# A change to a kernel

A Trainium2 kernel in raw Bass. Each change is traced through the code before it is run; then its result is given, and at the end why.

## The inputs

From the reference program:

~~~python
kernel_name = 'mk_flamingo_gated_d4_seqx_r4_5fc337'
~~~

The reference program's inputs, by name, type and shape:

~~~text
x: float32 [4, 512, 512]
ctx_512: float32 [4, 512, 128]
g_xattn: float32 [4]
g_ffn: float32 [4]
L0_xattn_W_k: float32 [128, 128]
L0_xattn_b_k: float32 [128]
L0_xattn_ln_gamma: float32 [512]
L0_xattn_ln_beta: float32 [512]
L0_ffn_W_syn: float32 [2048, 512]
L0_ffn_b_syn: float32 [2048]
L0_ffn_W_out: float32 [512, 2048]
L0_ffn_b_out: float32 [512]
L0_ffn_gamma: float32 [512]
L0_ffn_beta: float32 [512]
L1_xattn_Wq: float32 [128, 128]
L1_xattn_Wk: float32 [128, 128]
L1_xattn_gamma_raw: float32 []
L1_ffn_weight: float32 [512, 512]
L1_ffn_scale_weight: float32 [512]
L1_ffn_bias: float32 [512]
L2_xattn_Wq: float32 [2048, 512]
L2_xattn_w_kc_q: float32 [16, 128, 384]
L2_xattn_w_kc_kv: float32 [16, 128, 128]
L2_xattn_W_qr: float32 [16, 384, 64]
L2_xattn_W_kr: float32 [16, 128, 64]
L2_xattn_Wo: float32 [512, 2048]
L2_ffn_select_weight: float32 [8, 512, 8]
L2_ffn_select_mean_diff: float32 [8, 512]
L2_ffn_imp_center: float32 [8]
L2_ffn_imp_slope: float32 [8]
L2_ffn_lora_update: float32 [8, 512, 8]
L2_ffn_lora_degen: float32 [8, 512, 8]
L2_ffn_bias_w: float32 [8, 512]
L2_ffn_debias_w: float32 [8, 512]
L3_xattn_Wq: float32 [512, 512]
L3_xattn_Wkv_expand: float32 [1024, 128]
L3_xattn_Wout: float32 [512, 512]
L3_ffn_gate_w: float32 [2, 512]
L3_ffn_w_gate: float32 [2, 2048, 512]
L3_ffn_w_up: float32 [2, 2048, 512]
L3_ffn_w_down: float32 [2, 512, 2048]
~~~

## The kernel

This version passes the check below. Parts that the changes do not touch are left out, as marked.

~~~python
import math
from contextlib import ExitStack
import numpy as np
import concourse.bass as bass
# ... lines 5 to 10 stand in the diff
P = 128
B, S, D, DC = 4, 512, 512, 128
TILES = B * S // P
TB = S // P
C = D // P
HID = 2048
HC = HID // P
A_WORDS = 3 * B * S + 3 * DC + 1 + 11 * S + 32
BANK = 512
LN_EPS = 1e-5
class InOrder:
    def __init__(self, eng, sem):
        self.eng, self.sem, self.base, self.n = eng, sem, 0, 0
# ... lines 24 to 27 left out
    def later(self, instruction):
        self.n += 1
        instruction.then_inc(self.sem, 1)
    def enter(self, i, per):
        outer = (self.base, self.n)
        self.base, self.n = self.base + self.n + i * per, 0
        return outer
    def leave(self, outer, turns, per):
        assert self.n == per, f"{self.sem}: {self.n} steps a turn, not {per}"
        self.base, self.n = outer[0], outer[1] + turns * per
def program(nc, inp, out, stages=8):
    ctx = ExitStack()
    with ctx:
        sems = {}
        def sem(name):
            if name not in sems:
                sems[name] = ctx.enter_context(nc.semaphore(name))
            return sems[name]
# ... lines 46 to 52 stand in the diff
        minus_half = sb("minus_half", [P, TB])
        xn = sb("xn", [P, TB, D])
        xT_hi = sb("xT_hi", [P, C, S], F32R)
        xT_lo = sb("xT_lo", [P, C, S], F32R)
        ln_stats = sb("ln_stats", [P, TB, 6])
        ln_mv = sb("ln_mv", [P, TB, 2])
        ln_var = sb("ln_var", [P, TB])
        ln_rstd = sb("ln_rstd", [P, TB])
        def mm3(pe, o, l_hi, l_lo, r_hi, r_lo, start, stop):
            pe.matmul(o, l_hi, r_hi, start=start, stop=False)
            pe.matmul(o, l_hi, r_lo, start=False, stop=False)
            return pe.matmul(o, l_lo, r_hi, start=False, stop=stop)
        def plain(eng):
            eng.sem_inc(sem("plain"), 1)
        def end_stage(eng, n):
            eng.drain().then_inc(sem("stage_done"), 1)
# ... lines 69 to 75 stand in the diff
            for j in range(TB):
                (k.later if j < TB - 1 else k)(dve.bn_aggr(ln_mv[:, j, :], ln_stats[:, j, :]))
            dve.tensor_scalar(ln_var[:, :], ln_mv[:, :, 1], LN_EPS, None, ALU.add).then_inc(sem("ln_var"), 1)
            dve.wait_ge(sem("ln_rstd"), ln_turn(s, i) + 1)
            for j in range(TB):
                dve.tensor_scalar(xn[:, j, :], X[:, i * TB + j, :], ln_mv[:, j, 0:1], ln_rstd[:, j:j + 1],
                                  ALU.subtract, ALU.mult).then_inc(sem("ln_xn"), 1)
            dve.wait_ge(sem("ln_xn"), TB * (ln_turn(s, i) + 1))
            for j in range(TB):
                dve.wait_ge(sem("ln_xT_hi"), TB * ln_turn(s, i) + j + 1)
                q = slice(j * P, (j + 1) * P)
                dve.tensor_tensor(xT_lo[:, :, q], ps[:, j, :].rearrange("p (c t) -> p c t", c=C),
                                  xT_hi[:, :, q].bitcast(F32), ALU.subtract).then_inc(sem("ln_xT"), 1)
            dve.wait_ge(sem("ln_xT"), TB * (ln_turn(s, i) + 1))
        def norm_pool(pool, s, i):
            pool.wait_ge(sem("ln_var"), ln_turn(s, i) + 1)
            pool.tensor_tensor(ln_rstd[:, :], ln_var[:, :], minus_half[:, :], ALU.pow).then_inc(sem("ln_rstd"), 1)
        def norm_tensor(pe, s, i):
            for j in range(TB):
                pe.wait_ge(sem("ln_xn"), TB * ln_turn(s, i) + j + 1)
                for c in range(C):
                    t = pe.transpose(ps[:, j, c * P:(c + 1) * P], xn[:, j, c * P:(c + 1) * P], ident[:, :])
                t.then_inc(sem("ln_xT_ps"), 1)
            pe.wait_ge(sem("ln_xT"), TB * (ln_turn(s, i) + 1))
        def norm_scalar(act, s, i):
            for j in range(TB):
                act.wait_ge(sem("ln_xT_ps"), TB * ln_turn(s, i) + j + 1)
                act.activation(xT_hi[:, :, j * P:(j + 1) * P], ps[:, j, :].rearrange("p (c t) -> p c t", c=C),
                               ACT.Copy).then_inc(sem("ln_xT_hi"), 1)
# ... lines 105 to 262 left out
        g_diag = m("g_diag", [P, TB, P])
        stack["G"].close()
# ... lines 265 to 285 stand in the diff
            sp.dma_start(tg[:, 0:4], inp["g_xattn"].partition_broadcast(P)).then_inc(sem("tg_in"), 16)
            sp.dma_start(tg[:, 4:8], inp["g_ffn"].partition_broadcast(P)).then_inc(sem("tg_in"), 16)
            for dst, src in ((a_ctxT[:, :], inp["ctxT"]), (a_wk[:, :], inp["l0_wkT"]), (a_bk[:, :], inp["l0_bk"]),
                             (a_gamma[:, :], inp["l0_gamma"].partition_broadcast(P)),
                             (a_beta[:, :], inp["l0_beta"].partition_broadcast(P))):
                sp.dma_start(dst, src).then_inc(sem("a_in"), 16)
# ... lines 292 to 317 left out
                    sp.wait_ge(sem("e_blob_used"), n + 1)
# ... lines 319 to 336 left out
                    sp.wait_ge(sem("e_ctx_used"), i + 1)
# ... lines 338 to 352 left out
            if stages > 6:
                sp.wait_ge(sem("stage_done"), 24)
                for n, src in enumerate(("l3_wqT", "l3_woT", "l3_wkvT")):
                    sp.wait_ge(sem("g_raw_used"), n)
                    dst = g_w[:, :, :] if n < 2 else g_w[:, 0:2, :].rearrange("p a n -> p (a n)")
                    sp.dma_start(dst, inp[src]).then_inc(sem("g_in"), 16)
                with sp.Fori(0, B) as i:
                    sp.wait_ge(sem("g_ctx_used"), i + 1)
# ... lines 361 to 376 stand in the diff
            k(pool.memset(ident[:, :], 0.0))
            k(pool.memset(ones[:, :], 1.0))
            k(pool.memset(minus_half[:, :], -0.5))
            pool.affine_select(out=ident[:, :], in_=ident[:, :], compare_op=ALU.not_equal, fill=1.0, base=0,
                               pattern=[[-1, P]], channel_multiplier=1).then_inc(sem("consts"), 1)
# ... lines 382 to 387 left out
            if stages > 1:
                with pool.Fori(0, B) as i:
# ... lines 390 to 392 left out
                    k.leave(o, B, 1 + SEARCH_POOL_STEPS * ROUNDS)
                    for j in range(TB):
# ... lines 395 to 401 stand in the diff
                        pool.affine_select(out=g_mask[:, :], in_=g_mask[:, :], compare_op=ALU.is_ge, fill=NEG, base=0,
# ... lines 403 to 416 stand in the diff
            act.activation(tg[:, :], tg[:, :], ACT.Tanh).then_inc(sem("tg"), 1)
            act.wait_ge(sem("a_in"), 80)
            act.activation(a_ctx_hi[:, :], a_ctxT[:, :], ACT.Copy).then_inc(sem("weights_hi"), 1)
            act.activation(a_wk_hi[:, :], a_wk[:, :], ACT.Copy).then_inc(sem("weights_hi"), 1)
            with act.Fori(0, B) as i:
# ... lines 422 to 431 left out
                for j in range(TB):
                    act.wait_ge(sem("a_max"), i * TB + j + 1)
                    act.activation(a_sim[:, j % 2, :], a_sim[:, j % 2, :], ACT.Exp, bias=a_st[:, j % 2, 9:10],
                                   accum_out=a_st[:, j % 2, 10:11]).then_inc(sem("a_exp"), 1)
# ... lines 436 to 451 left out
                act.activation(c_ctx_hi[:, :], c_ctxT[:, :], ACT.Copy).then_inc(sem("weights_hi"), 1)
                act.activation(c_w_hi[:, :, :], c_w[:, :, :], ACT.Copy).then_inc(sem("weights_hi"), 1)
# ... lines 454 to 469 left out
                act.activation(d_w_hi[:, :, :], d_w[:, :, :], ACT.Copy).then_inc(sem("weights_hi"), 1)
# ... lines 471 to 528 left out
                act.activation(f_w_hi[:, :, :], f_w[:, :, :], ACT.Copy).then_inc(sem("weights_hi"), 1)
                act.activation(f_d_hi[:, :], f_d[:, :], ACT.Copy).then_inc(sem("weights_hi"), 1)
                with act.Fori(0, B) as i:
                    norm_scalar(act, "f", i)
                    act.wait_ge(sem("ln_xn"), TB * (ln_turn("f", i) + 1))
# ... lines 534 to 541 left out
            if stages > 6:
                for n, dst in enumerate((g_wq_hi, g_wo_hi)):
                    act.wait_ge(sem("g_in"), 16 * (n + 1))
                    act.activation(dst[:, :, :], g_w[:, :, :], ACT.Copy).then_inc(sem("weights_hi"), 1)
                act.wait_ge(sem("g_in"), 48)
                act.activation(g_wkv_hi[:, :], g_w[:, 0:2, :].rearrange("p a n -> p (a n)"), ACT.Copy).then_inc(sem("weights_hi"), 1)
                act.wait_ge(sem("g_mask"), 1)
                act.activation(g_mask_r[:, :], g_mask[:, :], ACT.Copy).then_inc(sem("weights_hi"), 1)
                act.activation(g_ident_r[:, :], ident[:, :], ACT.Copy).then_inc(sem("weights_hi"), 1)
# ... lines 551 to 557 left out
                def g_exp_scalar(h, hh):
                    for t in range(TB):
                        act.wait_ge(sem("score_max"), h * TB + t + 1)
                        act.activation(g_p[:, t, 0:(t + 1) * P], ps[:, t, 0:(t + 1) * P], ACT.Exp, bias=g_st[:, hh % 2, t:t + 1],
                                       accum_out=g_st[:, hh % 2, 4 + t:5 + t]).then_inc(sem("exp"), 1)
# ... lines 563 to 577 left out
                with act.Fori(0, B) as i:
# ... lines 579 to 581 left out
                    for m_ in range(C):
                        act.wait_ge(sem("g_q_ps"), i * C + m_ + 1)
                        act.activation(g_qT[:, m_, :], ps[:, 2 + m_ % 2, :], ACT.Copy, scale=G_SCALE).then_inc(sem("g_q"), 1)
                        act.wait_ge(sem("g_k_ps"), i * C + m_ + 1)
                        act.activation(g_kT[:, m_, :], ps[:, 4 + m_ % 2, :], ACT.Copy).then_inc(sem("g_k"), 1)
# ... lines 587 to 590 left out
                    with act.Fori(0, C - 1) as g:
                        g_heads_scalar(i * C + g, g, False)
# ... lines 593 to 634 stand in the diff
            k = InOrder(dve, sem("dve_steps"))
            dve.wait_ge(sem("consts"), 1)
            dve.wait_ge(sem("tg"), 1)
            dve.wait_ge(sem("weights_hi"), HI_BEFORE["a"] + 2)
            k(dve.tensor_tensor(a_ctx_lo[:, :], a_ctxT[:, :], a_ctx_hi[:, :].bitcast(F32), ALU.subtract))
            dve.tensor_tensor(a_wk_lo[:, :], a_wk[:, :], a_wk_hi[:, :].bitcast(F32), ALU.subtract).then_inc(sem("weights"), 1)
            dve.wait_ge(sem("weights"), READY["a"])
            with dve.Fori(0, B) as i:
                per = 2 * TB + TB * 9
# ... lines 644 to 702 left out
                dve.sem_inc(sem("weights"), 1)
# ... lines 704 to 755 left out
                dve.wait_ge(sem("weights_hi"), HI_BEFORE["c"] + 2)
                k(dve.tensor_tensor(c_ctx_lo[:, :], c_ctxT[:, :], c_ctx_hi[:, :].bitcast(F32), ALU.subtract))
                dve.tensor_tensor(c_w_lo[:, :, :], c_w[:, :, :], c_w_hi[:, :, :].bitcast(F32), ALU.subtract).then_inc(sem("weights"), 1)
# ... lines 759 to 801 left out
                dve.wait_ge(sem("weights_hi"), HI_BEFORE["d"] + 1)
                dve.tensor_tensor(d_w_lo[:, :, :], d_w[:, :, :], d_w_hi[:, :, :].bitcast(F32), ALU.subtract).then_inc(sem("weights"), 1)
# ... lines 804 to 818 left out
                dve.memset(e_zero[:, :].bitcast(F32), 0.0).then_inc(sem("zeros"), 1)
# ... lines 820 to 858 left out
                                              ALU.subtract).then_inc(sem("e_mg"), 1)
                            dve.tensor_tensor(g_[1], ps[:, 2, :], g_[0].bitcast(F32), ALU.subtract).then_inc(sem("e_mg"), 1)
                        dve.wait_ge(sem("e_wkr_hi"), 2 * i + v + 1)
                        dve.wait_ge(sem("e_mg"), 4 * (2 * i + v + 1) + 1)
# ... lines 863 to 865 left out
                        dve.sem_inc(sem("e_blob_used"), 1)
# ... lines 867 to 877 left out
                    dve.sem_inc(sem("e_ctx_used"), 1)
# ... lines 879 to 906 left out
                dve.wait_ge(sem("weights_hi"), HI_BEFORE["f"] + 2)
                k(dve.tensor_tensor(f_w_lo[:, :, :], f_w[:, :, :], f_w_hi[:, :, :].bitcast(F32), ALU.subtract))
                k(dve.tensor_tensor(f_d_lo[:, :], f_d[:, :], f_d_hi[:, :].bitcast(F32), ALU.subtract))
                dve.tensor_tensor(f_q[:, :, :], f_q[:, :, :], f_w[:, :, :], ALU.mult).then_inc(sem("weights"), 1)
# ... lines 911 to 965 left out
            if stages > 6:
                for n, (dst, hi) in enumerate(((g_wq_lo, g_wq_hi), (g_wo_lo, g_wo_hi))):
                    dve.wait_ge(sem("weights_hi"), HI_BEFORE["g"] + n + 1)
                    dve.tensor_tensor(dst[:, :, :], g_w[:, :, :], hi[:, :, :].bitcast(F32), ALU.subtract).then_inc(sem("g_raw_used"), 1)
                dve.wait_ge(sem("weights_hi"), HI_BEFORE["g"] + 5)
                dve.tensor_tensor(g_wkv_lo[:, :], g_w[:, 0:2, :].rearrange("p a n -> p (a n)"), g_wkv_hi[:, :].bitcast(F32), ALU.subtract)\
                    .then_inc(sem("weights"), 1)
# ... lines 973 to 1006 left out
                with dve.Fori(0, B) as i:
                    per = 2 * TB + C * 4
# ... lines 1009 to 1011 left out
                    dve.tensor_tensor(g_ctx_lo[:, :], g_ctxT[:, :], g_ctx_hi[:, :].bitcast(F32), ALU.subtract).then_inc(sem("g_ctx_used"), 1)
# ... lines 1013 to 1018 left out
                    with dve.Fori(0, C - 1) as g:
                        o2 = k.enter(g, 4)
# ... lines 1021 to 1023 left out
                    for j in range(TB):
                        n = i * TB + j
                        dve.wait_ge(sem("y_ps"), 2 * TILES + n + 1)
                        dve.scalar_tensor_tensor(X[:, n, :], ps[:, 2 + j % 2, :], tg[:, 3:4], X[:, n, :], ALU.mult, ALU.add)\
                            .then_inc(sem("y_used"), 1)
                    dve.wait_ge(sem("y_used"), 2 * TILES + TB * (i + 1))
# ... lines 1030 to 1105 stand in the diff
            pe.wait_ge(sem("consts"), 1)
            pe.wait_ge(sem("weights"), READY["a"])
            with pe.Fori(0, B) as i:
                norm_tensor(pe, "a", i)
# ... lines 1110 to 1131 left out
                pe.wait_ge(sem("weights"), READY["b"])
# ... lines 1133 to 1169 left out
                pe.wait_ge(sem("weights"), READY["c"])
# ... lines 1171 to 1192 left out
                pe.wait_ge(sem("weights"), READY["d"])
# ... lines 1194 to 1278 left out
                            pe.wait_ge(sem("e_mg"), 2 * n + 1)
# ... lines 1280 to 1284 left out
                        pe.wait_ge(sem("e_mg"), 4 * (2 * i + v + 1) + 1)
# ... lines 1286 to 1292 left out
                    pe.wait_ge(sem("zeros"), 1)
# ... lines 1294 to 1314 left out
                pe.wait_ge(sem("weights"), READY["f"])
# ... lines 1316 to 1339 left out
            if stages > 6:
                pe.wait_ge(sem("weights"), READY["g"])
# ... lines 1342 to 1376 left out
                with pe.Fori(0, B) as i:
                    norm_tensor(pe, "g", i)
                    pe.wait_ge(sem("g_ctx_used"), i + 2)
# ... lines 1380 to 1399 left out
                    for j in range(TB):
                        if j >= 2:
                            pe.wait_ge(sem("y_used"), 2 * TILES + i * TB + j - 1)
                        q = slice(j * P, (j + 1) * P)
                        for c in range(C):
                            t = mm3(pe, ps[:, 2 + j % 2, :], xT_hi[:, c, q], xT_lo[:, c, q], g_wo_hi[:, c, :], g_wo_lo[:, c, :], c == 0, c == C - 1)
                        t.then_inc(sem("y_ps"), 1)
# ... lines 1407 to 1462 stand in the diff
READY = {stage: n + 1 for n, stage in enumerate("abcdfgh")}
E_HEADS, E_R, E_CQ = 16, 64, 384
E_CUTS = np.cumsum([0, E_CQ, 3 * E_R, D, DC, D]).tolist()
# ... lines 1466 to 1473 left out
F_N, F_K = 136, 72
G_HD = 32
# ... lines 1476 to 1481 stand in the diff
SIM_K = max(1, int(S * 0.3))
SIM1_SCALE = 1.0 / (math.sqrt(32.0) * 4)
def layout(v):
    f = np.ascontiguousarray
    def cut(a):
        return f(a.reshape(a.shape[0] // P, P, a.shape[1]).transpose(1, 0, 2))
    ctx2 = v["ctx_512"].reshape(B * S, DC)
    return {
# ... lines 1490 to 1499 left out
        **rope(),
        "ctx": f(ctx2.reshape(B, TB, P, DC).transpose(0, 2, 1, 3)),
# ... lines 1502 to 1510 stand in the diff
    sin, cos = (np.repeat(t(freqs).astype(np.float32), 2, axis=-1) for t in (np.sin, np.cos))
    sin = np.concatenate([-sin[:, :DC // 2], sin[:, DC // 2:]], 1)
    return {n: np.ascontiguousarray(t.reshape(TB, P, DC).transpose(1, 0, 2)) for n, t in (("cos", cos), ("sin", sin))}
# ... lines 1514 to 1531 left out
def experts(v):
    g, u = (v[n].reshape(2, HC, P, C, P).transpose(0, 1, 4, 3, 2).reshape(2, HC, P, D) for n in ("L3_ffn_w_gate", "L3_ffn_w_up"))
    d = v["L3_ffn_w_down"].transpose(0, 2, 1).reshape(2, HC, P, D)
    return np.ascontiguousarray(np.concatenate([g, u, d], 3)).reshape(2 * HC, P, H_BLOB)
# ... lines 1536 to 1546 left out
~~~

## The check

Each version is built for the chip and then run in the instruction-level simulator with its race detector on. The run must end, and the outputs must be finite and agree with the reference within bounds. A version can fail by a data race, a semaphore race, a deadlock, NaN or inf, wrong values, a read of memory that it has not written, or a refusal by the build. The simulator fills memory that was never written with NaN and refuses most reads of bytes that still belong to an earlier tile.

## Change 1, to the kernel above

~~~diff
--- before.py
+++ after.py
@@ -5,6 +5,7 @@
 from concourse import mybir
 F32 = mybir.dt.float32
 F32R = mybir.dt.float32r
+I32 = mybir.dt.int32
 ALU = mybir.AluOpType
 ACT = mybir.ActivationFunctionType
 AX = mybir.AxisListType
@@ -46,7 +47,8 @@
         def sb(name, shape, dt=F32, where=ctx):
             return where.enter_context(nc.sbuf_tensor(name, shape, dt))
         ps = ctx.enter_context(nc.psum_tensor("ps", [P, 8, BANK], F32))
-        X = sb("X", [P, TILES, D])
+        X_rows = sb("X_rows", [P, TILES, ROW])
+        X = X_rows[:, :, 0:D]
         tg = sb("tg", [P, 8])
         ident = sb("ident", [P, P])
         ones = sb("ones", [P, P])
@@ -69,7 +71,7 @@
             eng.wait_ge(sem("stage_done"), 4 * (n + 1))
         def ln_turn(s, i):
             return B * "abcdefgh".index(s) + i
-        def norm_vector(dve, k, s, i, X=X):
+        def norm_vector(dve, k, s, i):
             for j in range(TB):
                 (k.later if j < TB - 1 else k)(dve.bn_stats(ln_stats[:, j, :], X[:, i * TB + j, :]))
             plain(dve)
@@ -265,21 +267,31 @@
         m = mem("H")
         h_w = m("h_w", [P, 2, H_BLOB])
         h_w_hi, h_w_lo = m("h_w_hi", [P, 2, H_BLOB], F32R), m("h_w_lo", [P, 2, H_BLOB], F32R)
-        h_diag, h_gain = m("h_diag", [P, 2, S]), m("h_gain", [P, 2, S])
-        h_gw = m("h_gw", [P, C, 2])
-        h_gw_hi, h_gw_lo = m("h_gw_hi", [P, C, 2], F32R), m("h_gw_lo", [P, C, 2], F32R)
+        h_gw = m("h_gw", [P, 2, D])
+        h_junk = m("h_junk", [P, D])
+        h_before = m("h_before", [P, P])
+        h_const = m("h_const", [P, 2 * TILES + 2 * B])
+        h_stats, h_mv = m("h_stats", [P, TILES, 6]), m("h_mv", [P, TILES, 2])
+        h_r = m("h_r", [P, 8, TILES])
+        h_cum = m("h_cum", [P, 2, 32])
+        h_pos, h_id = m("h_pos", [P, TILES], I32), m("h_id", [P, TILES], I32)
+        h_slot, h_same = m("h_slot", [P, H_SLOTS + 1]), m("h_same", [P, B])
+        h_pick = m("h_pick", [P, 8])
+        h_go = m("h_go", [P, 8], I32)
+        h_extra = m("h_extra", [P, TB, ROW])
+        h_gain = m("h_gain", [P, 2, TB])
+        h_y = m("h_y", [P, TB, D])
+        h_x2_hi, h_x2_lo = m("h_x2_hi", [P, C, S], F32R), m("h_x2_lo", [P, C, S], F32R)
         h_sg = m("h_sg", [P, 2, S])
         h_h = m("h_h", [P, 2, S])
         h_h_hi, h_h_lo = m("h_h_hi", [P, 2, S], F32R), m("h_h_lo", [P, 2, S], F32R)
-        h_l = m("h_l", [P, 6, TB, 2])
-        h_s = m("h_s", [P, 4, TB])
-        h_zero = m("h_zero", [P, S], F32R)
+        h_xT = [(xT_hi, xT_lo), (h_x2_hi, h_x2_lo)]
+        h_sorted = nc.dram_tensor("h_sorted", (B * S, ROW), F32, kind="Internal").ap()
         stack["H"].close()
         block = ctx.enter_context(nc.Block())
         @block.sync
         def _(sp):
-            for name in ("e_blob_used", "e_blob_used", "e_ctx_used", "e_g_used0", "e_g_used1", "g_ctx_used", "h_gu_used", "h_gu_used", "h_d_used", "h_d_used",
-                         "h_down", "h_down", "h_gu_ps", "h_gu_ps", "h_h", "h_h", "e_mg", "e_pair_kept0", "e_pair_kept1"):
+            for name in ("e_blob_used", "e_blob_used", "e_ctx_used", "e_g_used0", "e_g_used1", "g_ctx_used", "e_mg", "e_pair_kept0", "e_pair_kept1"):
                 sp.sem_inc(sem(name), 1)
             sp.sem_inc(sem("qk_ps"), QK_AHEAD)
             sp.dma_start(X[:, 0:TB, :], inp["x"][:, 0:TB, :]).then_inc(sem("x_in"), 16)
@@ -361,16 +373,32 @@
                     sp.dma_start(g_ctxT[:, :], inp["ctxT"][:, bass.ts(i, S)]).then_inc(sem("g_ctx_in"), 16)
             if stages > 7:
                 sp.wait_ge(sem("stage_done"), 28)
-                sp.dma_start(h_gw[:, :, :], inp["l3_gateT"]).then_inc(sem("h_gw_in"), 16)
-                with sp.Fori(0, B) as i:
-                    with sp.Fori(0, HC) as f:
-                        for u in range(2):
-                            n = i * (2 * HC) + f * 2 + u
-                            sp.wait_ge(sem("h_gu_used"), n + 1)
-                            sp.dma_start(h_w[:, u, 0:2 * D], inp["l3_blob"][f * 2 + u, :, 0:2 * D]).then_inc(sem(f"h_gu_in{u}"), 16)
-                            sp.wait_ge(sem("h_d_used"), n + 1)
-                            sp.dma_start(h_w[:, u, 2 * D:], inp["l3_blob"][f * 2 + u, :, 2 * D:]).then_inc(sem(f"h_d_in{u}"), 16)
-            sp.wait_ge(sem("x_out"), 16 * B)
+                for e in range(2):
+                    sp.dma_start(h_gw[:, e, :], inp["l3_gate"][e].partition_broadcast(P)).then_inc(sem("h_route_in"), 16)
+                sp.dma_start(h_const[:, :], inp["route"]).then_inc(sem("h_route_in"), 16)
+                def h_load(n, chunk):
+                    u = n % 2
+                    if n >= 2:
+                        sp.wait_ge(sem("h_gu_lo"), n - 1)
+                    sp.dma_start(h_w[:, u, 0:2 * D], inp["l3_blob"][chunk, :, 0:2 * D]).then_inc(sem(f"h_gu_in{u}"), 16)
+                    if n >= 2:
+                        sp.wait_ge(sem("h_d_lo"), n - 1)
+                    sp.dma_start(h_w[:, u, 2 * D:], inp["l3_blob"][chunk, :, 2 * D:]).then_inc(sem(f"h_d_in{u}"), 16)
+                h_load(0, HC)
+                h_load(1, HC + 1)
+                blocks = h_sorted.rearrange("(b j p) d -> b p j d", b=B, p=P)
+                sp.wait_ge(sem("h_route"), 5)
+                first = [sp.value_load(h_go[0:1, b:b + 1], min_val=0, max_val=HC) for b in range(B)]
+                mixed = sp.value_load(h_go[0:1, B:B + 1], min_val=0, max_val=B - 1)
+                sp.wait_ge(sem("h_scattered"), 16 * TILES)
+                sp.dma_start(h_extra[:, :, :], blocks[mixed]).then_inc(sem("h_block_in"), 16)
+                for b in range(B):
+                    sp.wait_ge(sem("h_block_in"), 16 * (b + 1))
+                    sp.dma_start(X_rows[:, b * TB:(b + 1) * TB, :], blocks[b]).then_inc(sem("h_block_in"), 16)
+                for n in range(2, H_SLOTS * HC):
+                    s, f = n // HC, n % HC
+                    h_load(n, first[s - 1] + f if s else HC + f)
+            sp.wait_ge(sem("x_out"), 16 * TILES)
         @block.gpsimd
         def _(pool):
             k = InOrder(pool, sem("pool_steps"))
@@ -395,7 +423,7 @@
                         pool.wait_ge(sem("b_y_var"), i * TB + j + 1)
                         pool.tensor_tensor(b_st[:, 8:9], b_st[:, 7:8], minus_half[:, 0:1], ALU.pow).then_inc(sem("b_y_rstd"), 1)
                 end_stage(pool, 1)
-            for n, name in enumerate("cdefgh", 2):
+            for n, name in enumerate("cdefg", 2):
                 if stages > n:
                     if name == "g":
                         k(pool.memset(g_mask[:, :], 0.0))
@@ -403,14 +431,36 @@
                                            pattern=[[-1, P]], channel_multiplier=1).then_inc(sem("g_mask"), 1)
                     with pool.Fori(0, B) as i:
                         norm_pool(pool, name, i)
-                        if name == "h":
-                            pool.wait_ge(sem("h_y_used"), TB * (i + 1))
-                            pool.dma_start(out[:, bass.ts(i, TB), :], X[:, bass.ts(i, TB), :]).then_inc(sem("x_out"), 16)
                         if name == "c":
                             o = k.enter(i, 1 + SEARCH_POOL_STEPS * ROUNDS)
                             search_pool(pool, k, "c", i, *(c_tk[:, r, :] for r in range(6)), SIM_K, S)
                             k.leave(o, B, 1 + SEARCH_POOL_STEPS * ROUNDS)
                     end_stage(pool, n)
+            if stages > 7:
+                k(pool.memset(h_before[:, :], 1.0))
+                pool.affine_select(out=h_before[:, :], in_=h_before[:, :], compare_op=ALU.is_gt, fill=0.0, base=0,
+                                   pattern=[[1, P]], channel_multiplier=-1).then_inc(sem("h_pool"), 1)
+                pool.wait_ge(sem("h_route"), 1)
+                pool.tensor_tensor(h_r[:, 1, :], h_r[:, 0, :], minus_half[:, 0:1].broadcast_to([P, TILES]), ALU.pow).then_inc(sem("h_pool"), 1)
+                pool.wait_ge(sem("h_route"), 4)
+                for n in range(TILES):
+                    pool.indirect_dma_start(h_sorted[:, :], bass.IndirectOffsetOnAxis(h_pos[:, n:n + 1], 0), X_rows[:, n, :], None)\
+                        .then_inc(sem("h_scattered"), 16)
+                rows = out.rearrange("p c d -> (p c) d")
+                for s in range(H_SLOTS):
+                    pool.wait_ge(sem("ln_var"), ln_turn("h", s) + 1)
+                    pool.tensor_tensor(ln_rstd[:, :], ln_var[:, :], minus_half[:, :], ALU.pow).then_inc(sem("ln_rstd"), 1)
+                    if s >= 2:
+                        pool.wait_ge(sem("h_y_used"), TB * s)
+                        for t in range(TB * (s - 2), TB * (s - 1)):
+                            pool.indirect_dma_start(rows, bass.IndirectOffsetOnAxis(h_id[:, t:t + 1], 0), X_rows[:, t, 0:D], None)\
+                                .then_inc(sem("x_out"), 16)
+                for j in range(TB):
+                    pool.wait_ge(sem("h_y_used"), TB * (H_SLOTS - 1) + j + 1)
+                    t = TB * (B - 1) + j
+                    pool.indirect_dma_start(rows, bass.IndirectOffsetOnAxis(h_id[:, t:t + 1], 0), X_rows[:, t, 0:D], None)\
+                        .then_inc(sem("x_out"), 16)
+                end_stage(pool, 7)
         @block.scalar
         def _(act):
             act.wait_ge(sem("tg_in"), 32)
@@ -593,42 +643,44 @@
                     g_heads_scalar(i * C + C - 1, C - 1, True)
                 end_stage(act, 6)
             if stages > 7:
-                act.wait_ge(sem("h_gw_in"), 16)
-                act.activation(h_gw_hi[:, :, :], h_gw[:, :, :], ACT.Copy).then_inc(sem("weights_hi"), 1)
-                def h_gu_scalar(m_, u):
-                    n = 2 * m_ + u
-                    act.wait_ge(sem(f"h_gu_in{u}"), 16 * (m_ + 1))
+                def h_gu_scalar(n):
+                    u = n % 2
+                    act.wait_ge(sem(f"h_gu_in{u}"), 16 * (n // 2 + 1))
+                    if n >= 2:
+                        act.wait_ge(sem("h_gu_ps"), n - 1)
+                    act.activation(h_w_hi[:, u, 0:2 * D], h_w[:, u, 0:2 * D], ACT.Copy).then_inc(sem("h_gu_hi"), 1)
+                def h_d_scalar(n):
+                    u = n % 2
+                    act.wait_ge(sem(f"h_d_in{u}"), 16 * (n // 2 + 1))
+                    if n >= 2:
+                        act.wait_ge(sem("h_down"), n - 1)
+                    act.activation(h_w_hi[:, u, 2 * D:], h_w[:, u, 2 * D:], ACT.Copy).then_inc(sem("h_d_hi"), 1)
+                def h_hidden_scalar(n):
+                    u = n % 2
                     act.wait_ge(sem("h_gu_ps"), n + 1)
-                    act.activation(h_w_hi[:, u, 0:2 * D], h_w[:, u, 0:2 * D], ACT.Copy).then_inc(sem("h_gu_hi"), 1)
-                def h_d_scalar(m_, u):
-                    n = 2 * m_ + u
-                    act.wait_ge(sem(f"h_d_in{u}"), 16 * (m_ + 1))
-                    act.wait_ge(sem("h_down"), n + 1)
-                    act.activation(h_w_hi[:, u, 2 * D:], h_w[:, u, 2 * D:], ACT.Copy).then_inc(sem("h_d_hi"), 1)
-                def h_hidden_scalar(n, u):
-                    act.wait_ge(sem("h_gu_ps"), n + 3)
                     act.activation(h_sg[:, u, :], ps[:, u, :], ACT.Silu).then_inc(sem("h_sg"), 1)
-                    act.wait_ge(sem("h_h"), n + 3)
+                    act.wait_ge(sem("h_h"), n + 1)
                     act.activation(h_h_hi[:, u, :], h_h[:, u, :], ACT.Copy).then_inc(sem("h_h_hi"), 1)
-                with act.Fori(0, B) as i:
-                    h_gu_scalar(i * HC, 0)
-                    h_gu_scalar(i * HC, 1)
-                    h_d_scalar(i * HC, 0)
-                    norm_scalar(act, "h", i)
-                    act.wait_ge(sem("h_logit"), i + 1)
-                    act.activation(h_l[:, 2, :, :], h_l[:, 1, :, :], ACT.Exp).then_inc(sem("h_le"), 1)
-                    with act.Fori(0, HC - 1) as f:
-                        m_ = i * HC + f
-                        h_hidden_scalar(2 * m_, 0)
-                        h_gu_scalar(m_ + 1, 0)
-                        h_d_scalar(m_, 1)
-                        h_hidden_scalar(2 * m_ + 1, 1)
-                        h_gu_scalar(m_ + 1, 1)
-                        h_d_scalar(m_ + 1, 0)
-                    last = (i + 1) * HC - 1
-                    h_hidden_scalar(2 * last, 0)
-                    h_d_scalar(last, 1)
-                    h_hidden_scalar(2 * last + 1, 1)
+                def h_turned_scalar(s, j, bank):
+                    act.wait_ge(sem("ln_xT_ps"), TB * ln_turn("h", s) + j + 1)
+                    act.activation(h_xT[s % 2][0][:, :, j * P:(j + 1) * P], ps[:, bank, :].rearrange("p (c t) -> p c t", c=C), ACT.Copy)\
+                        .then_inc(sem("ln_xT_hi"), 1)
+                act.wait_ge(sem("h_route"), 2)
+                act.activation(h_r[:, 5, :], h_r[:, 4, :], ACT.Exp).then_inc(sem("h_e"), 1)
+                h_gu_scalar(0)
+                h_gu_scalar(1)
+                h_d_scalar(0)
+                for j in range(TB):
+                    h_turned_scalar(0, j, j)
+                for n in range(H_SLOTS * HC):
+                    s, f = n // HC, n % HC
+                    h_hidden_scalar(n)
+                    if H_TURN <= f < H_TURN + TB and s + 1 < H_SLOTS:
+                        h_turned_scalar(s + 1, f - H_TURN, n % 2)
+                    if n + 2 < H_SLOTS * HC:
+                        h_gu_scalar(n + 2)
+                    if n + 1 < H_SLOTS * HC:
+                        h_d_scalar(n + 1)
                 end_stage(act, 7)
         @block.vector
         def _(dve):
@@ -1030,76 +1082,132 @@
                     k.leave(o, B, per)
                 end_stage(dve, 6)
             if stages > 7:
-                dve.wait_ge(sem("weights_hi"), HI_BEFORE["h"] + 1)
-                dve.memset(h_zero[:, :].bitcast(F32), 0.0).then_inc(sem("zeros"), 1)
-                dve.tensor_tensor(h_gw_lo[:, :, :], h_gw[:, :, :], h_gw_hi[:, :, :].bitcast(F32), ALU.subtract).then_inc(sem("weights"), 1)
-                def h_gu_vector(n, u):
+                dve.wait_ge(sem("h_route_in"), 48)
+                h_idx, h_rows = h_const[:, 0:TILES], h_const[:, TILES:2 * TILES]
+                starts, numbers = h_const[:, 2 * TILES:2 * TILES + B], h_const[:, 2 * TILES + B:]
+                var, rstd, raw, d, neg, ex, s1, s0 = (h_r[:, q, :] for q in range(8))
+                k(dve.tensor_tensor(h_gw[:, 0, :], h_gw[:, 1, :], h_gw[:, 0, :], ALU.subtract))
+                k.later(dve.memset(h_cum[:, :, :], 0.0))
+                for n in range(TILES):
+                    k(dve.bn_stats(h_stats[:, n, :], X[:, n, :]))
+                    k(dve.bn_aggr(h_mv[:, n, :], h_stats[:, n, :]))
+                    k.later(dve.scalar_tensor_tensor(h_junk[:, :], X[:, n, :], h_mv[:, n, 0:1], h_gw[:, 0, :], ALU.subtract, ALU.mult,
+                                                     accum_out=raw[:, n:n + 1]))
+                dve.tensor_scalar(var, h_mv[:, :, 1], LN_EPS, None, ALU.add).then_inc(sem("h_route"), 1)
+                dve.wait_ge(sem("h_pool"), 2)
+                dve.wait_ge(k.sem, k.base + k.n)
+                k(dve.tensor_tensor(d, raw, rstd, ALU.mult))
+                dve.scalar_tensor_tensor(neg, d, -1.0, d, ALU.mult, ALU.min).then_inc(sem("h_route"), 1)
+                k(dve.tensor_scalar(s1, d, 0.0, None, ALU.is_gt))
+                k(dve.tensor_scalar(s0, s1, -1.0, 1.0, ALU.mult, ALU.add))
+                k(dve.tensor_copy(h_cum[:, 0, 8:8 + TILES], s0))
+                for q, by in enumerate((1, 2, 4, 8)):
+                    src, dst = h_cum[:, q % 2, :], h_cum[:, 1 - q % 2, :]
+                    t = dve.tensor_tensor(dst[:, 8:8 + TILES], src[:, 8:8 + TILES], src[:, 8 - by:8 - by + TILES], ALU.add)
+                    k(t) if by < 8 else t.then_inc(sem("h_route"), 1)
+                k.later(dve.tensor_tensor(h_idx, h_idx, s1, ALU.mult))
+                k.later(dve.tensor_copy(X_rows[:, :, D + 1], s1))
+                for q in (2, 3):
+                    k.later(dve.tensor_copy(X_rows[:, :, D + q], h_rows))
+                dve.wait_ge(sem("h_e"), 1)
+                k(dve.tensor_scalar(ex, ex, 1.0, None, ALU.add))
+                k(dve.reciprocal(ex, ex))
+                k(dve.tensor_scalar(X_rows[:, :, D], ex, tg[:, 7:8], None, ALU.mult))
+                dve.wait_ge(sem("h_rank_ps"), 1)
+                k.later(dve.tensor_copy(h_pick[:, 0:1], ps[:, 0, TILES:TILES + 1]))
+                dve.tensor_tensor(h_pos[:, :], h_idx, ps[:, 0, 0:TILES], ALU.add).then_inc(sem("h_route"), 1)
+                dve.wait_ge(k.sem, k.base + k.n)
+                n0, mixed = h_pick[:, 0:1], h_pick[:, 1:2]
+                k(dve.tensor_scalar(h_slot[:, 1:1 + B], starts, n0, None, ALU.is_ge))
+                k(dve.tensor_scalar(h_pick[:, 4:4 + B - 1], starts[:, 1:B], n0, None, ALU.is_le))
+                k(dve.tensor_reduce(mixed, h_pick[:, 4:4 + B - 1], AX.X, ALU.add))
+                k(dve.tensor_scalar(h_same[:, :], numbers, mixed, None, ALU.is_equal))
+                k(dve.tensor_tensor(h_pick[:, 4:4 + B], h_same[:, :], h_slot[:, 1:1 + B], ALU.mult))
+                k(dve.tensor_reduce(h_pick[:, 2:3], h_pick[:, 4:4 + B], AX.X, ALU.add))
+                k(dve.tensor_scalar(h_slot[:, 0:1], h_pick[:, 2:3], 1.0, None, ALU.add))
+                k(dve.tensor_scalar(h_go[:, 0:B], h_slot[:, 1:1 + B], float(HC), None, ALU.mult))
+                dve.tensor_copy(h_go[:, B:B + 1], mixed).then_inc(sem("h_route"), 1)
+                def h_gu_vector(n):
+                    u = n % 2
                     dve.wait_ge(sem("h_gu_hi"), n + 1)
                     dve.tensor_tensor(h_w_lo[:, u, 0:2 * D], h_w[:, u, 0:2 * D], h_w_hi[:, u, 0:2 * D].bitcast(F32), ALU.subtract)\
-                        .then_inc(sem("h_gu_used"), 1)
-                def h_d_vector(n, u):
+                        .then_inc(sem("h_gu_lo"), 1)
+                def h_d_vector(n):
+                    u = n % 2
                     dve.wait_ge(sem("h_d_hi"), n + 1)
                     dve.tensor_tensor(h_w_lo[:, u, 2 * D:], h_w[:, u, 2 * D:], h_w_hi[:, u, 2 * D:].bitcast(F32), ALU.subtract)\
-                        .then_inc(sem("h_d_used"), 1)
-                def h_hidden_vector(n, u, e):
+                        .then_inc(sem("h_d_lo"), 1)
+                def h_hidden_vector(n):
+                    u = n % 2
                     dve.wait_ge(sem("h_sg"), n + 1)
-                    k(dve.tensor_tensor(h_sg[:, u, :], ps[:, 2 + u, :], h_sg[:, u, :], ALU.mult))
-                    dve.tensor_tensor(h_h[:, u, :], h_sg[:, u, :], h_gain[:, e, :], ALU.mult).then_inc(sem("h_h"), 1)
+                    dve.tensor_tensor(h_h[:, u, :], ps[:, 2 + u, :], h_sg[:, u, :], ALU.mult).then_inc(sem("h_h"), 1)
                     dve.wait_ge(sem("h_h_hi"), n + 1)
                     dve.tensor_tensor(h_h_lo[:, u, :], h_h[:, u, :], h_h_hi[:, u, :].bitcast(F32), ALU.subtract).then_inc(sem("h_h_lo"), 1)
-                with dve.Fori(0, B) as i:
-                    per = 2 * TB + 9 + 2 * TB - 1 + 2 * HC
-                    o = k.enter(i, per)
-                    first = i * 2 * HC
-                    h_gu_vector(first, 0)
-                    h_gu_vector(first + 1, 1)
-                    h_d_vector(first, 0)
-                    norm_vector(dve, k, "h", i)
-                    dve.wait_ge(sem("h_l_ps"), i + 1)
-                    k(dve.tensor_copy(h_l[:, 0, :, :], ps[:, 0, 0:2 * TB].rearrange("p (t e) -> p t e", t=TB)))
-                    k(dve.tensor_reduce(h_s[:, 0, :], h_l[:, 0, :, :], AX.X, ALU.max))
-                    dve.tensor_tensor(h_l[:, 1, :, :], h_l[:, 0, :, :], h_s[:, 0, :].unsqueeze(2).broadcast_to([P, TB, 2]), ALU.subtract)\
-                        .then_inc(sem("h_logit"), 1)
-                    dve.wait_ge(sem("h_le"), i + 1)
-                    ee = h_l[:, 2, :, :]
-                    k(dve.tensor_reduce(h_s[:, 1, :], ee, AX.X, ALU.add))
-                    k(dve.reciprocal(h_s[:, 1, :], h_s[:, 1, :]))
-                    k(dve.tensor_tensor(h_l[:, 3, :, :], ee, h_s[:, 1, :].unsqueeze(2).broadcast_to([P, TB, 2]), ALU.mult))
-                    p0, p1 = h_l[:, 3, :, 0], h_l[:, 3, :, 1]
-                    k(dve.tensor_tensor(h_l[:, 4, :, 1], p1, p0, ALU.is_gt))
-                    k(dve.tensor_scalar(h_l[:, 4, :, 0], h_l[:, 4, :, 1], -1.0, 1.0, ALU.mult, ALU.add))
-                    k(dve.tensor_tensor(h_l[:, 5, :, :], h_l[:, 4, :, :], h_l[:, 3, :, :], ALU.mult))
-                    k(dve.tensor_scalar(h_l[:, 5, :, :], h_l[:, 5, :, :], tg[:, 7:8], None, ALU.mult))
-                    for n in range(2 * TB):
-                        e, j = n // TB, n % TB
-                        t = dve.tensor_scalar(h_diag[:, e, j * P:(j + 1) * P], ident[:, :], h_l[:, 5, j, e:e + 1], None, ALU.mult)
-                        k(t) if n < 2 * TB - 1 else t.then_inc(sem("h_diag"), 1)
-                    dve.wait_ge(sem("h_gain_ps"), i + 1)
-                    dve.tensor_copy(h_gain[:, :, :], ps[:, 2:4, :]).then_inc(sem("h_gain"), 1)
-                    dve.wait_ge(sem("h_gain"), i + 1)
-                    for e in range(2):
-                        turns = HC // 2 - e
-                        plain(dve)
-                        with dve.Fori(0, turns) as f:
-                            o2 = k.enter(f, 2)
-                            n = first + e * HC + 2 * f
-                            h_hidden_vector(n, 0, e)
-                            h_gu_vector(n + 2, 0)
-                            h_d_vector(n + 1, 1)
-                            h_hidden_vector(n + 1, 1, e)
-                            h_gu_vector(n + 3, 1)
-                            h_d_vector(n + 2, 0)
-                        k.leave(o2, turns, 2)
-                    last = first + 2 * HC - 2
-                    h_hidden_vector(last, 0, 1)
-                    h_d_vector(last + 1, 1)
-                    h_hidden_vector(last + 1, 1, 1)
-                    dve.wait_ge(sem("h_y_ps"), i + 1)
-                    for j in range(TB):
-                        n = i * TB + j
-                        dve.tensor_tensor(X[:, n, :], ps[:, 4 + j, :], X[:, n, :], ALU.add).then_inc(sem("h_y_used"), 1)
-                    dve.wait_ge(sem("h_y_used"), TB * (i + 1))
-                    k.leave(o, B, per)
+                def h_x(s):
+                    return X_rows[:, (s - 1) * TB:s * TB, :] if s else h_extra[:, :, :]
+                def h_stats_vector(s, j):
+                    if j == 0:
+                        dve.wait_ge(sem("h_block_in"), 16 * (s + 1))
+                    k(dve.bn_stats(ln_stats[:, j, :], h_x(s)[:, j, 0:D]))
+                    k(dve.bn_aggr(ln_mv[:, j, :], ln_stats[:, j, :]))
+                def h_var_vector(s):
+                    dve.tensor_scalar(ln_var[:, :], ln_mv[:, :, 1], LN_EPS, None, ALU.add).then_inc(sem("ln_var"), 1)
+                    k(dve.tensor_scalar(h_gain[:, s % 2, :], h_x(s)[:, :, D + 1], h_slot[:, s:s + 1], None, ALU.is_equal))
+                    k(dve.tensor_tensor(h_gain[:, s % 2, :], h_gain[:, s % 2, :], h_x(s)[:, :, D], ALU.mult))
+                    if s:
+                        k(dve.tensor_copy(h_id[:, (s - 1) * TB:s * TB], h_x(s)[:, :, D + 2]))
+                def h_xn_vector(s, j):
+                    if j == 0:
+                        dve.wait_ge(sem("ln_rstd"), ln_turn("h", s) + 1)
+                    dve.tensor_scalar(xn[:, j, :], h_x(s)[:, j, 0:D], ln_mv[:, j, 0:1], ln_rstd[:, j:j + 1],
+                                      ALU.subtract, ALU.mult).then_inc(sem("ln_xn"), 1)
+                def h_turned_vector(s, j, bank):
+                    hi, lo = (x[:, :, j * P:(j + 1) * P] for x in h_xT[s % 2])
+                    dve.wait_ge(sem("ln_xT_hi"), TB * ln_turn("h", s) + j + 1)
+                    dve.tensor_tensor(lo, ps[:, bank, :].rearrange("p (c t) -> p c t", c=C), hi.bitcast(F32), ALU.subtract).then_inc(sem("ln_xT"), 1)
+                def h_extra_vector(s, j):
+                    k(dve.scalar_tensor_tensor(h_x(s)[:, j, 0:D], h_y[:, j, :], h_same[:, s - 1:s], h_x(s)[:, j, 0:D], ALU.mult, ALU.add))
+                def h_out_vector(s):
+                    dve.wait_ge(sem("h_down"), HC * (s + 1))
+                    for j in range(TB):
+                        if s:
+                            dve.scalar_tensor_tensor(h_x(s)[:, j, 0:D], ps[:, 4 + j, :], h_gain[:, s % 2, j:j + 1], h_x(s)[:, j, 0:D], ALU.mult, ALU.add)\
+                                .then_inc(sem("h_y_used"), 1)
+                        else:
+                            dve.tensor_scalar(h_y[:, j, :], ps[:, 4 + j, :], h_gain[:, 0, j:j + 1], None, ALU.mult).then_inc(sem("h_y_used"), 1)
+                    dve.wait_ge(sem("h_y_used"), TB * (s + 1))
+                h_gu_vector(0)
+                h_gu_vector(1)
+                h_d_vector(0)
+                for j in range(TB):
+                    h_stats_vector(0, j)
+                h_var_vector(0)
+                for j in range(TB):
+                    h_xn_vector(0, j)
+                for j in range(TB):
+                    h_turned_vector(0, j, j)
+                for n in range(H_SLOTS * HC):
+                    s, f = n // HC, n % HC
+                    h_hidden_vector(n)
+                    if f == 0 and s:
+                        h_out_vector(s - 1)
+                    if s + 1 < H_SLOTS and H_TURN <= f < H_TURN + TB:
+                        h_turned_vector(s + 1, f - H_TURN, n % 2)
+                    if n + 2 < H_SLOTS * HC:
+                        h_gu_vector(n + 2)
+                    if n + 1 < H_SLOTS * HC:
+                        h_d_vector(n + 1)
+                    if s + 1 < H_SLOTS:
+                        if f < TB:
+                            h_stats_vector(s + 1, f)
+                        if f == TB:
+                            h_var_vector(s + 1)
+                        if f in (TB + 1, TB + 2):
+                            for j in range(2):
+                                h_xn_vector(s + 1, 2 * (f - TB - 1) + j)
+                    if s and H_TURN + TB <= f < H_TURN + 2 * TB:
+                        h_extra_vector(s, f - H_TURN - TB)
+                h_out_vector(H_SLOTS - 1)
                 end_stage(dve, 7)
         @block.tensor
         def _(pe):
@@ -1407,56 +1515,53 @@
                     pe.wait_ge(sem("y_used"), 2 * TILES + TB * (i + 1))
                 end_stage(pe, 6)
             if stages > 7:
-                pe.wait_ge(sem("weights"), READY["h"])
-                pe.wait_ge(sem("zeros"), 2)
-                def h_gate_up(n, u):
-                    pe.wait_ge(sem("h_gu_used"), n + 3)
-                    pe.wait_ge(sem("h_h"), n + 1)
+                pe.wait_ge(sem("h_pool"), 1)
+                pe.wait_ge(sem("h_route"), 3)
+                pe.matmul(ps[:, 0, 0:TILES + 2], ones[:, :], h_cum[:, 0, 7:7 + TILES + 2], start=True, stop=False)
+                pe.matmul(ps[:, 0, 0:TILES], h_before[:, :], h_r[:, 7, :], start=False, stop=True).then_inc(sem("h_rank_ps"), 1)
+                def h_turned_tensor(s, j, bank):
+                    pe.wait_ge(sem("ln_xn"), TB * ln_turn("h", s) + j + 1)
+                    for c in range(C):
+                        t = pe.transpose(ps[:, bank, c * P:(c + 1) * P], xn[:, j, c * P:(c + 1) * P], ident[:, :])
+                    t.then_inc(sem("ln_xT_ps"), 1)
+                def h_gate_up(n):
+                    s, f, u = n // HC, n % HC, n % 2
+                    if f == 0:
+                        pe.wait_ge(sem("ln_xT"), TB * ln_turn("h", s + 1))
+                    if s + 1 < H_SLOTS and H_TURN + 2 <= f < H_TURN + 2 + TB:
+                        pe.wait_ge(sem("ln_xT"), TB * ln_turn("h", s + 1) + f - H_TURN - 1)
+                    pe.wait_ge(sem("h_gu_lo"), n + 1)
+                    if n >= 2:
+                        pe.wait_ge(sem("h_h"), n - 1)
+                    hi, lo = h_xT[s % 2]
                     for w in range(2):
                         for c in range(C):
                             q = slice(w * D + c * P, w * D + (c + 1) * P)
-                            t = mm3(pe, ps[:, 2 * w + u, :], h_w_hi[:, u, q], h_w_lo[:, u, q], xT_hi[:, c, :], xT_lo[:, c, :], c == 0, c == C - 1)
+                            t = mm3(pe, ps[:, 2 * w + u, :], h_w_hi[:, u, q], h_w_lo[:, u, q], hi[:, c, :], lo[:, c, :], c == 0, c == C - 1)
                     t.then_inc(sem("h_gu_ps"), 1)
-                def h_down(n, u):
-                    pe.wait_ge(sem("h_d_used"), n + 3)
+                def h_down(n):
+                    s, f, u = n // HC, n % HC, n % 2
+                    pe.wait_ge(sem("h_d_lo"), n + 1)
                     pe.wait_ge(sem("h_h_lo"), n + 1)
+                    if f == 0 and s:
+                        pe.wait_ge(sem("h_y_used"), TB * s)
                     for j in range(TB):
                         q = slice(j * P, (j + 1) * P)
-                        for a, b in ((h_h_hi, h_w_hi), (h_h_hi, h_w_lo), (h_h_lo, h_w_hi)):
-                            t = pe.matmul(ps[:, 4 + j, :], a[:, u, q], b[:, u, 2 * D:], start=False, stop=False, skip_group_check=True)
+                        t = mm3(pe, ps[:, 4 + j, :], h_h_hi[:, u, q], h_h_lo[:, u, q], h_w_hi[:, u, 2 * D:], h_w_lo[:, u, 2 * D:], f == 0, f == HC - 1)
                     t.then_inc(sem("h_down"), 1)
-                with pe.Fori(0, B) as i:
-                    norm_tensor(pe, "h", i)
-                    for j in range(TB):
-                        q = slice(j * P, (j + 1) * P)
-                        for c in range(C):
-                            t = mm3(pe, ps[:, 0, 2 * j:2 * j + 2], xT_hi[:, c, q], xT_lo[:, c, q], h_gw_hi[:, c, :], h_gw_lo[:, c, :], c == 0, c == C - 1)
-                    t.then_inc(sem("h_l_ps"), 1)
-                    pe.wait_ge(sem("h_logit"), i + 1)
-                    for j in range(TB):
-                        pe.matmul(ps[:, 4 + j, :], h_zero[:, 0:P], h_zero[:, :], start=True, stop=False, skip_group_check=True)
-                    pe.wait_ge(sem("h_diag"), i + 1)
-                    for e in range(2):
-                        t = pe.matmul(ps[:, 2 + e, :], ones[:, :], h_diag[:, e, :], start=True, stop=True)
-                    t.then_inc(sem("h_gain_ps"), 1)
-                    pe.wait_ge(sem("h_gain"), i + 1)
-                    first = i * 2 * HC
-                    h_gate_up(first, 0)
-                    plain(pe)
-                    with pe.Fori(0, HC - 1) as f:
-                        n = first + 2 * f
-                        h_gate_up(n + 1, 1)
-                        h_down(n, 0)
-                        h_gate_up(n + 2, 0)
-                        h_down(n + 1, 1)
-                    last = first + 2 * HC - 2
-                    h_gate_up(last + 1, 1)
-                    h_down(last, 0)
-                    h_down(last + 1, 1)
-                    for j in range(TB):
-                        t = pe.matmul(ps[:, 4 + j, :], h_zero[:, 0:P], h_zero[:, :], start=False, stop=True, skip_group_check=True)
-                    t.then_inc(sem("h_y_ps"), 1)
-                    pe.wait_ge(sem("h_y_used"), TB * (i + 1))
+                for j in range(TB):
+                    if j == 0:
+                        pe.wait_ge(sem("h_route"), 4)
+                    h_turned_tensor(0, j, j)
+                h_gate_up(0)
+                for n in range(H_SLOTS * HC):
+                    s, f = n // HC, n % HC
+                    if n + 1 < H_SLOTS * HC:
+                        h_gate_up(n + 1)
+                    if s + 1 < H_SLOTS and H_TURN <= f < H_TURN + TB:
+                        pe.wait_ge(sem("h_sg"), n + 1)
+                        h_turned_tensor(s + 1, f - H_TURN, n % 2)
+                    h_down(n)
                 end_stage(pe, 7)
 NEG = -1.0e30
 HI_BEFORE = {"a": 0, "c": 2, "d": 4, "f": 5, "g": 7, "h": 12}
@@ -1476,6 +1581,8 @@
 G_HEADS_BEFORE = B * E_HEADS
 G_SCALE = float(1.0 / np.sqrt(np.float32(32)))
 H_BLOB = 3 * D
+ROW = D + 4
+H_SLOTS, H_TURN = B + 1, 7
 SYN_K = max(1, int(HID * (1.0 - 0.9)))
 ROUNDS = 26
 SEARCH_STEPS, SEARCH_POOL_STEPS = 6, 5
@@ -1502,9 +1609,13 @@
         "l2_heads": heads(v), "l2_wkr": f(v["L2_xattn_W_kr"].reshape(8, 2, DC, E_R).transpose(0, 2, 1, 3).reshape(8, DC, P)),
         **select_ffn(v, cut),
         "l3_wqT": cut(v["L3_xattn_Wq"].T), "l3_woT": cut(v["L3_xattn_Wout"].T), "l3_wkvT": f(v["L3_xattn_Wkv_expand"].T),
-        "l3_gateT": cut(v["L3_ffn_gate_w"].T), "l3_blob": experts(v),
+        "l3_gate": f(v["L3_ffn_gate_w"]), "route": route(), "l3_blob": experts(v),
         "l1_wT": cut(v["L1_ffn_weight"].T), "l1_scale": f(v["L1_ffn_scale_weight"]), "l1_bias": f(v["L1_ffn_bias"]),
     }
+def route():
+    t, c = np.meshgrid(np.arange(P), np.arange(TILES), indexing="ij")
+    blocks = np.arange(B)[None, :].repeat(P, 0)
+    return np.concatenate([B * S - 1 - (c * P + t), t * TILES + c, blocks * S, blocks], 1).astype(np.float32)
 def rope():
     inv = (1.0 / np.float32(10000.0) ** (np.arange(0, DC, 2, dtype=np.float32) / np.float32(DC))).astype(np.float32)
     freqs = np.arange(S, dtype=np.float32)[:, None] * inv[None, :]
~~~

### Trace

1. Hunks in order.
- `I32` is added. `X` becomes `X_rows[:, :, 0:D]` with ROW = 516. `norm_vector` loses its `X` parameter.
- H memory gains routing buffers, `h_extra`, `h_y`, a second xT pair and DRAM `h_sorted`. `h_zero`, `h_diag` and `h_l` go.
- Sync drops the h primings, loads gates and constants, reads `h_go` into registers, reloads sorted blocks and streams 80 chunks.
- Pool builds `h_before`, scatters 16 tiles, does five pow turns and scatters the output.
- Scalar, Vector and Tensor get unrolled loops over n = 0..79. Bank 0 holds ranks, banks 0-3 gate/up and turns, banks 4-7 down.
- Host side adds `l3_gate` and `route`.

2. Space. `X_rows` grows by 16·4·4 = 256 bytes. H sums to 36,864 for weights, 16,384 for x2, 8,256 for extra, 8,192 for y, 16,384 for sg/h and about 8.4 KB of small buffers, near 94 KB. Permanent buffers add about 60 KB, under 208 KiB. Other stages' totals stand in left-out lines.

3. Are the gate scores right? `h_gw[:,0]` becomes w1−w0. `raw` accumulates (x−mean)·(w1−w0), `d = raw*rstd`, and `neg = min(-d, d)` = −|d|. 1/(1+exp(−|d|)) is the larger probability, times `tg[:,7:8]`. `s1 = d > 0` matches the old `p1 > p0`. `h_junk` is rewritten each trip, but the next `k(bn_stats)` has `k.later` steps counted before it. `dve.wait_ge(k.sem, ...)` covers the last `raw`. `h_pool` reaches 2 only after pow, which waits for `h_route` 1 on `var`. Exp waits for 2, and Vector waits for `h_e`.

4. Prefix sum. The passes go 0→1, 1→0, 0→1, 1→0, ending in half 0. `src[8-by:...]` reaches column 0 for by = 8, zeroed in both halves. The matmul reads columns 7..24: 7 is zero, 8..23 inclusive counts, 24 zero from the memset. Output column 16 is column 23, so n0. `h_before[k,m]` is 1 for m > k, so the second matmul adds earlier partitions' counts. It has start=False after a start over 18 columns, so bits are set and it adds. Column 16 gets no matmul with stop=True. The Trainium skill says `last_mm` has no effect and a synchronised read in mid-group is allowed. `h_rank_ps` orders the read; the group check is not visible.

5. Are positions unique? Expert-0 tokens get rank r. Expert-1 tokens get 2047−g+r, or 2047 minus the expert-1 tokens before. They fill 0..n0−1 and n0..2047 once each. The DMA rule against duplicate scatter indices is kept, both inside one DMA and across the 16.

6. Scatter inputs. Columns D..D+3 are all written. `k` on column D waits for the earlier laters before `h_pos` gives `h_route` 4. Pool waits for 4. Sync waits for `h_scattered` 256 = 16·16 before reading DRAM and overwriting `X_rows`, which also closes the read side. Whether the detector resolves indirect destinations by row is not shown; actual rows are disjoint.

7. Block choice. n0 = 700: starts 512 ≤ 700 give mixed = 1; slots are 0,0,1,1. The extra gets slot 0+1 = 1, matching chunks `HC + f`. n0 = 512: mixed = 1 has slot 1, extra gets 2, and no token equals 2, so gain is zero. n0 = 0 gives mixed 0, slot 1, likewise. n0 = 2048 gives mixed 3, slot 0, extra 1 with no such tokens. Registers: first is 0 or 16, plus f up to 31; mixed 0..3. `h_route` 5 follows every `h_go` write. `h_pick` is waited on through `k.sem` before use.

8. Weight stream. `h_load(2)` waits for `h_gu_lo` 1, given by `h_gu_vector(0)`. Scalar's copy for n waits for `h_gu_ps` n−1, so gate_up(n−2) has finished with hi and lo; d waits for `h_down` n−1 likewise. Input counts are 16·(n//2+1), and only one load per half is in flight. At n = 79 no later load is asked. The removed primings, two increments on each semaphore, are gone on both sides.

9. PSUM at the start. Could transpose into bank 0 meet the `h_pick` copy? Tensor waits for `h_route` 4, then `ln_xn` 113, issued after Vector waited for `k.sem`. gate_up(0) waits for `ln_xT` 4·29 = 116, all four turns.

10. Turns, slot 0, n = 7. Tensor issues gate_up(8) on banks 0 and 2, waits for `h_sg` 8, and transposes into bank 1, whose Silu is over. gate_up(9), f = 9, waits for `ln_xT` 116+1, that turn. n = 10 uses bank 0, and gate_up(12) waits for 116+4. Formula and range 9..12 fit. gate_up(16) waits for 120.

11. The xT pair: slot s+1 writes pair (s+1)%2, last read by slot s−1, whose gate_ups precede the `h_gu_ps` that Scalar has waited for. `xn` is rewritten at f = 5,6 after all transposes of it were seen through `ln_xT_hi`. `ln_rstd` is rewritten after a new `ln_var`, which follows those same waits.

12. Cycle at a slot edge, n = 16? Tensor at trip 15 does gate_up(16), then down(15), giving `h_down` 16. Vector at trip 16 does hidden(16), then `h_out_vector(0)` waits for 16. Tensor's gate_up(17) needs `h_gu_lo` 18 from trip 15, and down(16) waits for `h_y_used` 4. Scalar's `h_d_scalar(17)` waits for `h_down` 16. No cycle. At the end, `h_down` reaches 80 = HC·5.

13. Hidden buffers. Vector writes `h_h[u]` at n after `h_sg` n+1, from gate_up(n), which stands behind down(n−2) and its `h_h_lo` wait. That also closes `h_h_hi` against Tensor's reads; matmuls complete in program order.

14. Output. `h_y` is written at slot 1, f = 0, and waited on. `h_extra_vector` runs at f = 11..14 of slots 1..4, after normalisation of that block and before its `h_out_vector`. `h_gain` for s+1 is written at f = 4, after out(s−1) used that half at f = 0. Pool at s = 2 waits for `h_y_used` 8 and sends tiles 0..3, s = 3 and 4 send 4..11, and the tail sends 12..15. The total is 256, as Sync awaits. `h_id` = p·16+c matches `"(p c) d"`. `h_id` was stored with `k` before `h_y_used`.

15. Engine rules. Indirect DMA is on GpSimd, no Pool operand is in PSUM, PSUM writes are fp32, and no Vector instruction has two PSUM tensors. Names such as `d` and `var` become local to the Vector function; earlier uses in left-out lines cannot be checked.

16. Weighing. No printed wait or count fails. The riskiest access is the reload over `X_rows`, closed by `sp.wait_ge(sem("h_scattered"), 16 * TILES)`. Residual risks are the detector's view of indirect DMAs, the group check on column 16, and a near-tie in routing. The forecast is a pass.

Verdict before the run: it passes the check (chance of passing: 75 in 100).

### Result

The version passed the check. It also gave the right result on a Trainium2 chip.

## Why change 1 passed

A near version read memory that it had not written, or went out of bounds:

~~~text
RuntimeError: Attempt to read data for sbuf tensor X_rows (id: 6) accessed memory that's partially uninitialized
~~~

From that version to this one:

~~~diff
--- before.py
+++ after.py
@@ -1108,5 +1108,6 @@
                 k.later(dve.tensor_tensor(h_idx, h_idx, s1, ALU.mult))
                 k.later(dve.tensor_copy(X_rows[:, :, D + 1], s1))
-                k.later(dve.tensor_copy(X_rows[:, :, D + 2], h_rows))
+                for q in (2, 3):
+                    k.later(dve.tensor_copy(X_rows[:, :, D + q], h_rows))
                 dve.wait_ge(sem("h_e"), 1)
                 k(dve.tensor_scalar(ex, ex, 1.0, None, ALU.add))
@@ -1168,5 +1169,5 @@
                     k(dve.scalar_tensor_tensor(h_x(s)[:, j, 0:D], h_y[:, j, :], h_same[:, s - 1:s], h_x(s)[:, j, 0:D], ALU.mult, ALU.add))
                 def h_out_vector(s):
-                    dve.wait_ge(sem("h_y_ps"), s + 1)
+                    dve.wait_ge(sem("h_down"), HC * (s + 1))
                     for j in range(TB):
                         if s:
@@ -1549,7 +1550,4 @@
                         t = mm3(pe, ps[:, 4 + j, :], h_h_hi[:, u, q], h_h_lo[:, u, q], h_w_hi[:, u, 2 * D:], h_w_lo[:, u, 2 * D:], f == 0, f == HC - 1)
                     t.then_inc(sem("h_down"), 1)
-                    if f == HC - 1:
-                        pe.wait_ge(sem("h_down"), n + 1)
-                        pe.sem_inc(sem("h_y_ps"), 1)
                 for j in range(TB):
                     if j == 0:
~~~

The place most easily broken is the padded row. `ROW = D + 4` gives each token columns D to D+3, but the input DMA through `X` fills only columns 0 to D-1. The scatter into `h_sorted` reads the full row, `X_rows[:, n, :]`.

Every column therefore needs a writer first. `ex` times `tg[:,7:8]` goes to D, `s1` to D+1, and the loop `for q in (2, 3)` copies `h_rows` to D+2 and D+3. Pool scatters only after `pool.wait_ge(sem("h_route"), 4)`, whose increment follows those copies in the Vector program.

The near version wrote only D+2 in that place, so D+3 had no writer. Its message names `X_rows` as partially uninitialized. It does not name the reader, which is likely the first scatter, since the printed gate reads stay inside 0:D.

The deciding rule is the check's refusal of reads of unwritten memory, as the message shows. No printed computation uses D+3: gain, expert and row number come from D, D+1 and D+2. The near version's values would likely be right on a chip; not run.

The other differing lines replace the `h_y_ps` increment with a direct wait on `h_down`. They do not write `X_rows` column D+3 and do not explain the message.

The trace in hindsight. The forecast was right. Step 6 decided it: "Columns D..D+3 are all written" is the fact the near version lacks, though the step does not quote the loop that writes D+3, and step 16 ranks the reload as riskier. Recounted: `ln_xn` 113, `ln_xT` 116, 117 and 120, `h_down` 80, and 256 for both scatters hold.

Steps 3 and 6 lean on the `InOrder` call, whose lines are left out; steps 2 and 15 say where other stages are unseen. The result settles for this checker the doubts on indirect destinations, the group check on column 16, and reused names. The chip run gave the right result for its inputs; a near-tie in other inputs stays untested.

To carry over. When a change pads rows and a later DMA moves the whole row, list every column of the padded width and find its writer before that DMA, including padding that nothing computes with.
